# A change to a kernel

A Trainium2 kernel in raw Bass. Each change is traced through the code before it is run; then its result is given, and at the end why.

## The kernel

This version passes the check below. Parts that the changes do not touch are left out, as marked.

~~~python
from contextlib import ExitStack
import concourse.bass as bass
from concourse import mybir
ALU = mybir.AluOpType
ACT = mybir.ActivationFunctionType
AX = mybir.AxisListType
F32 = mybir.dt.float32
BF16 = mybir.dt.bfloat16
I32 = mybir.dt.int32
U32 = mybir.dt.uint32
ds = bass.ds
SP, PE = mybir.EngineType.SP, mybir.EngineType.PE
P = 128
MASKED = -1e30
EPS = 1e-5
SATURATED = 16.6355
UNROLL = 4
def bass_adaln_attention_moe(nc, x, wq, wk, wv, wo, gate_w, w_gate, w_up, w_down, ws_gate, ws_up,
                             ws_down, cond, w_mod, out):
    B, T, D = x.shape
    NE, _, M = w_gate.shape
    H, SINKS, WINDOW = 16, 4, 128
    DH = D // H
    SCALE = DH ** -0.5
    TOPK, ROUTE_SCALE = 2, 2.5
    C = D // P
    CH = H // C
    HG = H // 4
    TPB = T // P
    TILES = B * TPB
    GROUP = 4
    GPB = TPB // GROUP
    CAP = B * T // P + 1
    MAX_TILES = (B * T * TOPK - NE) // P + NE
    MAX_TILES += -MAX_TILES % UNROLL
    MIN_TILES = B * T * TOPK // P
    SURE = MIN_TILES + UNROLL
    SPARE = SURE + 2 * UNROLL - MIN_TILES
    TABLE = MAX_TILES + UNROLL
    ROWS = (NE * CAP + SPARE) * P
    NB = B * SINKS
    DA = DH + 1
    DX = D + 2
    NPAD = NE + SPARE
    HALVES = B * GPB
    SEG = HALVES * NE
    PER_HALF = GROUP * P * TOPK // P
    ROUND = 2.0 ** 23
    NR = NE + 2 * M
    assert WINDOW == P and D == 2 * P and M == P and H * SINKS == 64
    with ExitStack() as ctx:
        def sb(name, shape, dt=F32):
            return ctx.enter_context(nc.sbuf_tensor(name, shape, dt))
        def sem(name):
            return ctx.enter_context(nc.semaphore(name))
        slots = nc.dram_tensor("slots", (ROWS, DX), F32, kind="Internal").ap()
        ys = nc.dram_tensor("ys", (TOPK * B * T + NPAD * P, D), F32, kind="Internal").ap()
        mod_rows_out = nc.dram_tensor("mod_rows_out", (B, 4 * D), F32, kind="Internal").ap()
        bank = [ctx.enter_context(nc.psum_tensor(f"bank{i}", [P, 512], F32)) for i in range(8)]
# ... lines 60 to 99 left out
        GA, SB_, CB, GB = range(4)
        NORMED = slice(0, 2), slice(2, TPB - 1), slice(TPB - 1, TPB)
# ... lines 102 to 104 left out
        def norm_no(b, n):
            return norms.index(f"{n}{b}") + 1
        PT_BANK = 6, 6, 4, 6, 5
# ... lines 108 to 178 left out
        seg_end = table_mem[3][:, 0:SEG]
# ... lines 180 to 185 left out
        n_fours = sb("n_fours", [1, 2])
        silu_first = sb("silu_first", [1, 1])
        tab = sb("tab", [1, 2 * TABLE], I32)
        misc = sb("misc", [1, NE + 1], I32)
# ... lines 190 to 193 left out
        PAIR = 2
        PAIRS = TILES // PAIR
        AHEAD = 2 * (HALVES - 2)
        got_mem = [h_flat[:, n * 1024:(n + 1) * 1024] for n in range(2)]
        got_mem += [wmod_flat[:, n * 1024:(n + 1) * 1024] for n in range(3)] + [pt_flat[:, 1024:2048]]
        RING = len(got_mem)
        got_mem = [got_mem[p % RING] for p in range(AHEAD)]
        got_mem += [w_gu[:, n * 1024:(n + 1) * 1024] for n in range(PAIRS - AHEAD)]
        got_pair = [m.rearrange("p (t n d) -> p t n d", t=PAIR, n=TOPK) for m in got_mem]
        LAG = 2 * UNROLL
        def half_loaded(h):
            return (h + 1) * PER_HALF + NE
        def weigh_at(t):
            d, odd = divmod(t - half_loaded(0) - LAG - 2, 2)
            return d if d >= 0 and not odd and d < TILES else None
        def first_bank(d):
            return bank[4] if d < HEAD else bank[d % 2]
        HEAD = sum(weigh_at(t) is not None for t in range(SURE))
        names = """
# ... lines 213 to 221 left out
        rank_read slots_ready
        cnt_ps seg_ready seg_ps tb tables waited_apart e_ready part_ready both_ready gated_ready out_ready saved
        """.split()
        S = {n: sem(n) for n in names}
        ld_x = [sem(f"ld_x{b}") for b in range(B)]
# ... lines 227 to 230 left out
            y_out""".split()]
        scattered = [sem(f"scattered{j}") for j in range(0, TPB, 2)]
        got_in = [sem(f"got_in{r}") for r in range(RING)]
        got_last = ld_x[0:PAIR]
        def got(d, n):
            return got_pair[d // PAIR][:, d % PAIR, n, :]
        def xcols(t):
            return xs[:, ds(t * D, D)]
        def mbc(b, kind, n=1):
            return mod_bc[:, ds(b * (4 * D) + kind * D, n * D)]
        class Chain:
            def __init__(self, eng, s, i=0, per=0, at=0):
                self.eng, self.s, self.i, self.per, self.n = eng, s, i, per, at
            def done(self, ins, alone=False):
                ins.then_inc(self.s, 1)
                self.n += 1
                wait = wait_apart if alone else type(self.eng).wait_ge
                wait(self.eng, self.s, self.i * self.per + self.n)
        def wait_apart(eng, s, value):
            eng.wait_ge(s, value)
            if not isinstance(value, int):
                eng.sem_inc(S["waited_apart"], 1)
        def row_col(t):
            return t if t < SURE - 1 else SURE + t % UNROLL
        def pad_rows(j):
            return pads[:, 2 * j:2 * j + DX]
        def pad_experts(eng, engine, first):
            rows = nc.values_load_multi_w_load_instructions(
                misc[0:1, first:first + NE // 2], (engine,), min_val=0, max_val=ROWS - P,
                skip_runtime_bounds_check_because="a count of at most all tokens, on its expert's first row")[1]
            for j, row in enumerate(rows):
                eng.dma_start(slots[ds(row, P), :], pad_rows(first + j)).then_inc(S["pad_dmas"], 16)
        def tile_count(eng):
            last4 = eng.value_load(misc[0:1, NE:NE + 1], min_val=SURE // UNROLL,
                                   max_val=MAX_TILES // UNROLL - 1)
            return last4, eng.snap(last4 + 1)
        def table(engine, first, n, top):
            return nc.values_load_multi_w_load_instructions(
                tab[0:1, ds(first, n)], (engine,), min_val=0, max_val=top,
                skip_runtime_bounds_check_because="the experts' numbers and tiles are clamped where the table is made")[1]
        block = ctx.enter_context(nc.Block())
        @block.sync
        def _(sp):
# ... lines 274 to 284 left out
            for b in range(B):
                dst = xs[:, b * TPB * D:(b + 1) * TPB * D].rearrange("p (j d) -> p j d", d=D)
                sp.dma_start(dst, x[b].rearrange("(j p) d -> p j d", p=P)).then_inc(ld_x[b], 16)
                if b == 0:
                    sp.dma_start(w_route[:, :, NE:NE + M], chunks(ws_gate)).then_inc(S["ld_ws"], 16)
# ... lines 290 to 298 left out
            for b in range(B):
                sp.wait_ge(ld_x[b], 16)
                j = b * TPB + TPB - 2
                sp.dma_start(xs[P - SINKS:P, j * D:(j + 1) * D],
# ... lines 303 to 311 left out
            for s in range(SPARE):
                r = (NE * CAP + s) * P
                sp.dma_start(slots[r:r + P, :], pad_rows(NE + s)).then_inc(S["pad_dmas"], 16)
            sp.wait_ge(S["tables"], 1)
            pad_experts(sp, SP, 0)
            sp.wait_ge(S["tables"], 2)
            last4, fours = tile_count(sp)
            sp.wait_ge(S["pad_dmas"], 16 * (SPARE + NE))
            for s in scattered:
                sp.wait_ge(s, 2 * 16 * TOPK * B)
            def load(row, k):
                sp.dma_start(xt[:, k, :], slots[ds(row, P), :]).then_inc(xt_in[k], 16)
            def load_rows(p):
                t = p * PAIR
                sp.dma_start(got_pair[p], ys[t * TOPK * P:(t + PAIR) * TOPK * P, :]
                             .rearrange("(t p n) d -> p t n d", t=PAIR, n=TOPK)).then_inc(got_in[p % RING], 16)
            def save(t, n):
                sp.wait_ge(S["out_ready"], t + n)
                b, j = divmod(t, TPB)
                sp.dma_start(out[b, j * P:(j + n) * P, :].rearrange("(t p) d -> p t d", p=P),
                             xs[:, t * D:(t + n) * D].rearrange("p (t d) -> p t d", d=D)).then_inc(S["saved"], 16)
            def half_done(h):
                for k in range(UNROLL):
                    sp.wait_ge(y_out[k], half_loaded(h) // UNROLL * 16)
            for t in range(SURE + UNROLL):
                k, n = t % UNROLL, t // UNROLL
                if k == 0:
                    rows = table(SP, TABLE + t, UNROLL, ROWS - P)
                if n > 0:
                    sp.wait_ge(ex_tr_ps[k], n)
                    sp.wait_ge(row_ready[k], n)
                load(rows[k], k)
                h, at = divmod(t - half_loaded(0) - LAG, PER_HALF)
                if 0 <= h < HALVES - 3 and at < 2:
                    if at == 0:
                        half_done(h)
                    load_rows(2 * h + at)
                h = h - 2
                if h >= 0 and at == 0:
                    save(h * GROUP, GROUP)
            h = HALVES - 3
            half_done(h)
            load_rows(2 * h)
            load_rows(2 * h + 1)
            with sp.Fori(SURE // UNROLL, fours) as u:
                rows = table(SP, u * UNROLL + TABLE + UNROLL, UNROLL, ROWS - P)
                n = sp.snap(u + 1)
                for k in range(UNROLL):
                    wait_apart(sp, ex_tr_ps[k], n)
                    wait_apart(sp, row_ready[k], n)
                    load(rows[k], k)
            for k in range(UNROLL):
                wait_apart(sp, y_out[k], fours * 16)
                wait_apart(sp, xt_in[k], fours * 16 + 16)
            for p in range(AHEAD, PAIRS - 1):
                load_rows(p)
            p = PAIRS - 1
            for i in range(PAIR):
                t = p * PAIR + i
                sp.dma_start(got_pair[p][:, i], ys[t * TOPK * P:(t + 1) * TOPK * P, :]
                             .rearrange("(p n) d -> p n d", n=TOPK)).then_inc(got_last[i], 16)
            for t in range(HALVES // 2 * GROUP - GROUP, TILES - GROUP, GROUP):
                save(t, GROUP)
            for t in range(TILES - GROUP, TILES):
                save(t, 1)
            sp.wait_ge(S["saved"], 16 * (HALVES - 1 + GROUP))
        @block.gpsimd
        def _(pool):
            c = Chain(pool, S["const"])
# ... lines 381 to 433 left out
            def rsqrt(b, n, r):
                pool.wait_ge(S["ln_veps"], norm_no(b, n))
                pool.tensor_tensor(rstd[:, r], veps[:, r], minus_half[:, r], ALU.pow).then_inc(S["ln_rstd"], 1)
            def scatter(j):
                for k in range(TOPK):
                    pool.indirect_dma_start(
                        out=slots, out_offset=bass.IndirectOffsetOnAxis(ap=slot_i[:, k, j:j + 1], axis=0),
                        in_=h_sb[:, j, :], in_offset=None).then_inc(scattered[j // 2], 16)
            def norms_ahead(b):
                pool.wait_ge(S["ln_veps"], norm_no(b, "a"))
                pool.tensor_tensor(at_rs[:, 1:2], at_rs[:, 0:1], minus_half[:, 0:1], ALU.pow)\
                    .then_inc(S["ln_rstd"], 1)
                rsqrt(b, 0, NORMED[0])
# ... lines 447 to 468 left out
            pool.wait_ge(S["slots_ready"], B * GPB)
            for j in range(GROUP, TPB):
                scatter(j)
            pool.wait_ge(S["tables"], 2)
            last4, fours = tile_count(pool)
            def put(col, k):
                pool.indirect_dma_start(out=ys, out_offset=bass.IndirectOffsetOnAxis(ap=row_i[:, col:col + 1], axis=0),
                                        in_=y_sb[:, k, :], in_offset=None).then_inc(y_out[k], 16)
            def add_out(d):
                pool.wait_ge(S["gated_ready"], d + 1)
                pool.tensor_tensor(xcols(d), xcols(d), got(d, 0), ALU.add).then_inc(S["out_ready"], 1)
# ... lines 480 to 482 left out
                d = weigh_at(t - 2)
                if d is not None:
                    add_out(d)
            with pool.Fori(SURE // UNROLL, fours) as u:
                n = pool.snap(u + 1)
                for k in range(UNROLL):
                    wait_apart(pool, ex_y_sb[k], n)
# ... lines 490 to 493 left out
        def _(act):
# ... lines 495 to 512 left out
            def tanh(b, j):
                act.wait_ge(S["gu_ps"], b * TPB + j)
                act.activation(sg[:, (j - 1) % UNROLL, :], bank[1][:, NE:NE + M], ACT.Tanh, scale=0.5)\
                    .then_inc(S["tanh_ready"], 1)
            def act_copy(b, j):
                act.wait_ge(S["aps_ready"], b * TPB + j - 1)
                copy(act_t[:, (j - 2) % UNROLL, :], bank[2][:, 0:P]).then_inc(S["act_t_sb"], 1)
            def h_copy(b, j):
                act.wait_ge(S["tr_ps"], b * TPB + j + 1)
                copy(ht[:, j % UNROLL, :, :].rearrange("p c n -> p (c n)"), bank[0][:, 0:D]).then_inc(S["tr_sb"], 1)
            def at_exp(b, g):
                act.wait_ge(S["at_sub"], b * (HG + 1) + g + 1)
                if g == HG:
                    act.activation(p_sink[:], p_sink[:], ACT.Exp, scale=SCALE).then_inc(S["at_exp"], 1)
                    return
                for i in range(4):
                    h = 4 * g + i
                    last = act.activation(p_win[:, h, :], bank[4 + g % 2][:, i * P:(i + 1) * P], ACT.Exp, scale=SCALE,
                                          bias=less_max[:, h:h + 1])
                last.then_inc(S["at_exp"], 1)
            def at_probs(b, g):
                act.wait_ge(S["at_pt"], b * (HG + 1) + g + 1)
                if g < HG:
                    copy(pt_win[:, 4 * g:4 * g + 4, :].rearrange("p h n -> p (h n)"), bank[PT_BANK[g]][:])\
                        .then_inc(S["at_pts"], 1)
                else:
                    copy(pt_sink[:], bank[PT_BANK[g]][0:H * SINKS, 0:P]).then_inc(S["at_pts"], 1)
            def second_keys(b, heads):
                for i in heads:
                    last = act.activation(kt_bd[:, 1, i, :], bank[4][:, 2 * P:3 * P], ACT.Copy,
                                          scale=own_rows[:, i:i + 1])
                if i == CH - 1:
                    last.then_inc(S["at_qs"], 1)
# ... lines 546 to 594 left out
            act_copy(B, 1)
            act.wait_ge(S["tables"], 1)
            pad_experts(act, mybir.EngineType.Activation, NE // 2)
            act.activation(e_neg[:], val_all[:].rearrange("p k t -> p (k t)"), ACT.Exp, scale=-1.0)\
                .then_inc(S["e_ready"], 1)
            act.activation(silu_first[:], ones_row[0:1, 0:1], ACT.Silu)
            act.wait_ge(S["tables"], 2)
            last4, fours = tile_count(act)
            def ex_h(k, n):
                act.wait_ge(ex_tr_ps[k], n)
                copy(ht[:, k, :, :].rearrange("p c n -> p (c n)"), bank[k % 2][:, 0:D]).then_inc(ex_ht[k], 1)
            def ex_weights(k, e):
                copy(w_now[:, k % 2, :, :], w_gu[:].rearrange("p (c n) -> p c n", c=C)[:, :, ds(e, 2 * M)])\
                    .then_inc(ex_w[k], 1)
            def ex_s(k, n):
                act.wait_ge(ex_gu_ps[k], n)
                act.activation(sg[:, k, :], bank[2 + k % 2][:, 0:P], ACT.Silu).then_inc(ex_silu[k], 1)
            def weigh(d):
                p, i = divmod(d, PAIR)
                if p < PAIRS - 1:
                    act.wait_ge(got_in[p % RING], 16 * (p // RING + 1))
                else:
                    act.wait_ge(got_last[i], 2 * 16)
                if d > 0:
                    act.wait_ge(S["both_ready"], d if d < HEAD else d - 1)
                act.activation(first_bank(d)[:, 0:D], got(d, 0), ACT.Copy, scale=w_tok[:, d:d + 1])\
                    .then_inc(S["part_ready"], 1)
            act.wait_ge(S["ld_exp"], 16 * (2 * C + 1))
            ACTE = mybir.EngineType.Activation
# ... lines 624 to 626 left out
            for t in range(SURE):
                k, n = t % UNROLL, t // UNROLL + 1
                if k == UNROLL - 1:
                    e = table(ACTE, t + 1, UNROLL, (NE - 1) * 2 * M)
                ex_weights((k + 1) % UNROLL, e[(k + 1) % UNROLL])
                ex_h((k + 1) % UNROLL, n if k < UNROLL - 1 else n + 1)
                ex_s(k, n)
                d = weigh_at(t)
                if d is not None:
                    weigh(d)
            with act.Fori(SURE // UNROLL, fours) as u:
                e = table(ACTE, u * UNROLL + 1, UNROLL, (NE - 1) * 2 * M)
                n = act.snap(u + 1)
                for k in range(UNROLL - 1):
                    ex_weights(k + 1, e[k])
                    ex_h(k + 1, n)
                    ex_s(k, n)
                ex_weights(0, e[UNROLL - 1])
                ex_h(0, n + 1)
                ex_s(UNROLL - 1, n)
            wait_apart(act, ex_ht[0], fours + 1)
            for d in range(HEAD, TILES):
                weigh(d)
        @block.tensor
        def _(pe):
            mm = nc.tensor.matmul
            def transpose(o, i):
                n = i.shape[0]
                return nc.tensor.transpose(o, i, ident[0:n, 0:n])
            def at_tr(b):
                pe.wait_ge(S["at_xn"], b + 1)
                for k in range(C):
                    last = transpose(bank[7][:, k * P:(k + 1) * P], at_xn_sb[:, k * P:(k + 1) * P])
                last.then_inc(S["at_xnt"], 1)
# ... lines 661 to 738 left out
            def at_qkv(b):
                pe.wait_ge(S["at_h"], b * C + C)
                for w, c, o, s in ((wk_sb, 0, bank[5][:, 0:P], "at_k"), (wq_sb, 0, bank[4][:, 0:P], None),
                                   (wq_sb, 1, bank[4][:, P:2 * P], None), (wk_sb, 1, bank[4][:, 2 * P:3 * P], "at_q")):
                    for k in range(C):
                        last = mm(o, w[:, k, c * P:(c + 1) * P], at_ht[:, k, :], start=(k == 0), stop=(k == C - 1))
                    if s:
                        last.then_inc(S[s], 1)
                for k in range(C):
                    last = mm(bank[6][:, 0:D], at_ht[:, k, :], wv_sb[:, k, :], start=(k == 0), stop=(k == C - 1))
                last.then_inc(S["at_v"], 1)
            def at_sinks(b):
                pe.wait_ge(S["at_qs"], b * 2 + 1)
                for c in range(C):
                    last = mm(bank[7][:, c * CH * SINKS:(c + 1) * CH * SINKS], qt[:, c, :],
                              sink_kt[:, c, :, ds(b * SINKS, SINKS)], start=True, stop=True)
                last.then_inc(S["at_log"], 1)
            def at_logits(b, g):
                o = bank[4 + g % 2][:]
                if g >= 2:
                    pe.wait_ge(S["at_exp"], b * (HG + 1) + g - 1)
                if g == 0:
                    pe.wait_ge(S["at_ks"], b + 1)
                    pe.wait_ge(S["at_qs"], b * 2 + 2)
                mm(o, ident_b[:], causal_b[:].unsqueeze(1).to_broadcast([P, 4, P]), start=True, stop=False,
                   skip_group_check=True)
                c, i = divmod(4 * g, CH)
                mm(o, qt[:, c, :], kt_bd[:, c, i:i + 4, :].rearrange("p i n -> p (i n)"), start=False, stop=True,
                   skip_group_check=True).then_inc(S["at_log"], 1)
            def at_probs_t(b, g):
                (wait_apart if g == HG else type(pe).wait_ge)(pe, S["at_exp"], b * (HG + 1) + g + 1)
                if g in (1, 3):
                    pe.wait_ge(S["at_pts"], b * (HG + 1) + (g + 1) // 2)
                if g == HG:
                    transpose(bank[PT_BANK[g]][0:H * SINKS, 0:P], p_sink[:].rearrange("q h k -> q (h k)"))\
                        .then_inc(S["at_pt"], 1)
                    return
                for i in range(4):
                    last = transpose(bank[PT_BANK[g]][:, i * P:(i + 1) * P], p_win[:, 4 * g + i, :])
                last.then_inc(S["at_pt"], 1)
            def at_values(b):
                wait_apart(pe, S["at_pts"], b * (HG + 1) + HG + 1)
                mm(bank[7][:, 0:H * DA], pt_sink[:], sink_v[:, ds(b * (H * DA), H * DA)], start=True, stop=False,
                   skip_group_check=True)
                for h in range(H):
                    last = mm(bank[7][:, h * DA:(h + 1) * DA], pt_win[:, h, :], v_aug[:, h, :], start=False,
                              stop=(h == H - 1), skip_group_check=True)
                last.then_inc(S["at_o"], 1)
            def at_out_t(b):
                pe.wait_ge(S["at_on"], b + 1)
                for k in range(C):
                    last = transpose(bank[6][:, k * P:(k + 1) * P],
                                     o_n[:].rearrange("q h s -> q (h s)")[:, k * P:(k + 1) * P])
                last.then_inc(S["at_ot"], 1)
            def at_project(b):
                pe.wait_ge(S["at_ots"], b + 1)
                for k in range(C):
                    last = mm(bank[5][:, 0:D], o_t[:, k, :], wo_sb[:, k, :], start=(k == 0), stop=(k == C - 1))
                last.then_inc(S["at_out"], 1)
            def tr(b, j):
                pe.wait_ge(S["h_ready"], b * TPB + j + 1)
                for k in range(C):
                    last = transpose(bank[0][:, k * P:(k + 1) * P], h_sb[:, j, k * P:(k + 1) * P])
                last.then_inc(S["tr_ps"], 1)
            def gate_up(b, j, first=False):
                pe.wait_ge(S["tr_sb"], b * TPB + j)
                if not first or j >= 2:
                    pe.wait_ge(S["act_ready"], b * TPB + j - 1)
                    pe.wait_ge(S["lg_ready"], b * TPB + j - 1)
                for k in range(C):
                    last = mm(bank[1][:, 0:NR], ht[:, (j - 1) % UNROLL, k, :], w_route[:, k, :],
                              start=(k == 0), stop=(k == C - 1))
                last.then_inc(S["gu_ps"], 1)
            def act_tr(b, j, first=False):
                pe.wait_ge(S["act_ready"], b * TPB + j - 1)
                if not first or j >= 3:
                    pe.wait_ge(S["act_t_sb"], b * TPB + j - 2)
                transpose(bank[2][:, 0:P], act_sb[:, (j - 2) % UNROLL, :]).then_inc(S["aps_ready"], 1)
            def down(b, j, first=False):
                pe.wait_ge(S["act_t_sb"], b * TPB + j - 2)
                if j == 3:
                    pe.wait_ge(S["wsd_ready"], b + 1)
                if not first or j >= 4:
                    pe.wait_ge(S["y_added"], b * TPB + j - 3)
                if j == 2 or j == GROUP + 2:
                    pe.wait_ge(S["rank_read"], b * GPB + j // GROUP)
                mm(bank[3][:, 0:D], act_t[:, (j - 3) % UNROLL, :], wsd_gated[:], start=True, stop=True)\
                    .then_inc(S["y_ps"], 1)
# ... lines 827 to 905 left out
            pe.wait_ge(S["rt_ch"], RT_CH * GPB * B - AFTER_COUNTED)
            mm(bank[0][:, 0:SEG], ones_b[:], counted_b[:, 1:, :].rearrange("p l e -> p (l e)"), start=True, stop=True)\
                .then_inc(S["cnt_ps"], 1)
            down(B, 2)
            pe.wait_ge(S["seg_ready"], 1)
            mm(bank[4][:, 0:2 * P], ones_b[:], seg_diag[:].rearrange("p n t -> p (n t)"), start=True, stop=True)\
                .then_inc(S["seg_ps"], 1)
            pe.wait_ge(S["tables"], 2)
            pe.wait_ge(S["ld_exp"], 16 * (2 * C + 1))
            last4, fours = tile_count(pe)
            def ex_tr(k, n):
                pe.wait_ge(xt_in[k], n * 16)
                for c in range(C):
                    last = transpose(bank[k % 2][:, c * P:(c + 1) * P], xt[:, k, c * P:(c + 1) * P])
                last.then_inc(ex_tr_ps[k], 1)
            def ex_gu(k, n):
                pe.wait_ge(ex_ht[k], n)
                for half in range(2):
                    for c in range(C):
                        last = mm(bank[2 + k % 2][:, half * P:(half + 1) * P],
                                  w_now[:, k % 2, c, half * M:(half + 1) * M],
                                  ht[:, k, c, :], start=(c == 0), stop=(c == C - 1))
                last.then_inc(ex_gu_ps[k], 1)
            def ex_dn(k, e, n):
                pe.wait_ge(ex_act_sb[k], n)
                mm(bank[6 + k % 2][:, 0:D], act_t[:, k, :], w_dn[:, ds(e, D)], start=True, stop=True)\
                    .then_inc(ex_y_ps[k], 1)
            e = table(PE, 0, UNROLL, (NE - 1) * 2 * M)
            ex_tr(0, 1)
            for t in range(SURE):
                k, n = t % UNROLL, t // UNROLL + 1
                ex_tr((k + 1) % UNROLL, n if k < UNROLL - 1 else n + 1)
                if t == 1:
                    pe.wait_ge(S["y_added"], TILES)
                ex_gu(k, n)
                if t >= 1:
                    ex_dn((k - 1) % UNROLL, e[(k - 1) % UNROLL], n if k >= 1 else n - 1)
                if k == 0 and t > 0:
                    e = table(PE, t, UNROLL, (NE - 1) * 2 * M)
            with pe.Fori(SURE // UNROLL, fours) as u:
                e = table(PE, u * UNROLL - 1, UNROLL + 1, (NE - 1) * 2 * M)
                n = pe.snap(u + 1)
                for k in range(UNROLL):
                    ex_tr((k + 1) % UNROLL, n if k < UNROLL - 1 else n + 1)
                    ex_gu(k, n)
                    ex_dn((k - 1) % UNROLL, e[k], n if k >= 1 else u)
            e = table(PE, last4 * UNROLL + UNROLL - 1, 1, (NE - 1) * 2 * M)
            ex_dn(UNROLL - 1, e[0], fours)
        @block.vector
        def _(dve):
# ... lines 956 to 958 left out
            def at_norm(b, at):
                at.done(v.bn_stats(at_stats[:], xcols(b * TPB + TPB - 1)), alone=True)
                at.done(v.bn_aggr(at_mv[:], at_stats[:]))
                v.tensor_scalar(at_rs[:, 0:1], at_mv[:, 1:2], EPS, None, ALU.add).then_inc(S["ln_veps"], 1)
            def at_xn(b):
                dve.wait_ge(S["ln_rstd"], norm_no(b, "a"))
                v.tensor_scalar(at_xn_sb[:], xcols(b * TPB + TPB - 1), at_mv[:, 0:1], at_rs[:, 1:2], ALU.subtract,
                                ALU.mult).then_inc(S["at_xn"], 1)
            def at_modulate(b):
                dve.wait_ge(S["at_xnt"], b + 1)
                for k in range(C):
                    v.tensor_scalar(at_ht[:, k, :], bank[7][:, k * P:(k + 1) * P],
                                    mod_col[:, ds(b + (C + k) * B, 1)], mod_col[:, ds(b + k * B, 1)],
                                    ALU.mult, ALU.add).then_inc(S["at_h"], 1)
            def at_keys(b):
                dve.wait_ge(S["at_k"], b + 1)
                v.tensor_tensor(kt_bd[:, 0, :, :], bank[5][:, 0:P].unsqueeze(1).to_broadcast([P, CH, P]),
                                own_rows[:].unsqueeze(2).to_broadcast([P, CH, P]), ALU.mult).then_inc(S["at_ks"], 1)
            def at_sink_max(b, at):
                dve.wait_ge(S["at_log"], b * (HG + 1) + 1)
                at.done(v.tensor_reduce(m_sink[:], ls, AX.X, ALU.max))
            def at_less_max(b, g, at):
                dve.wait_ge(S["at_log"], b * (HG + 1) + g + 2)
                hs = slice(4 * g, 4 * g + 4)
                at.done(v.tensor_reduce(m_win[:, hs], lws[g], AX.X, ALU.max))
                at.done(v.tensor_tensor(m_all[:, hs], m_win[:, hs], m_sink[:, hs], ALU.max))
                v.tensor_scalar(less_max[:, hs], m_all[:, hs], -SCALE, None, ALU.mult).then_inc(S["at_sub"], 1)
            def at_sinks_less_max(b):
                v.tensor_tensor(p_sink[:], ls, m_all[:].unsqueeze(2).to_broadcast([P, H, SINKS]), ALU.subtract)\
                    .then_inc(S["at_sub"], 1)
            def at_normalise(b, at):
                dve.wait_ge(S["at_o"], b + 1)
                ob = bank[7][:, 0:H * DA].rearrange("q (h s) -> q h s", h=H)
                at.done(v.reciprocal(rden[:], ob[:, :, DH]))
                v.tensor_tensor(o_n[:], ob[:, :, 0:DH], rden[:].unsqueeze(2).to_broadcast([P, H, DH]), ALU.mult)\
                    .then_inc(S["at_on"], 1)
            def at_add(b, at):
                dve.wait_ge(S["at_out"], b + 1)
                at.done(v.tensor_tensor(o_g[:], bank[5][:, 0:D], mbc(b, GA), ALU.mult))
                tail = xcols(b * TPB + TPB - 1)
                v.tensor_tensor(tail, tail, o_g[:], ALU.add).then_inc(S["at_x"], 1)
            def norm_stats(b, n, ln):
                r = range(TPB)[NORMED[n]]
                for j in r:
                    v.bn_stats(st[:, j, :], xcols(b * TPB + j)).then_inc(S["ln_ch"], 1)
                    ln.n += 1
                dve.wait_ge(S["ln_ch"], ln.n)
                for j in r:
                    v.bn_aggr(mv[:, j, :], st[:, j, :]).then_inc(S["ln_ch"], 1)
                    ln.n += 1
                dve.wait_ge(S["ln_ch"], ln.n)
                v.tensor_scalar(veps[:, NORMED[n]], mv[:, NORMED[n], 1], EPS, None, ALU.add)\
                    .then_inc(S["ln_veps"], 1)
            def h_tile(b, j, first):
                dve.wait_ge(S["ln_rstd"], norm_no(b, 0 if j < 2 else 1 if j < TPB - 1 else 2))
                v.scalar_tensor_tensor(centred[:, j % 2, :], xcols(b * TPB + j), mv[:, j, 0:1], mbc(b, CB),
                                       ALU.subtract, ALU.mult).then_inc(S["h_cent"], 1)
                if not first:
                    dve.wait_ge(scattered[j // 2], b * (2 * 16 * TOPK))
                wait_apart(dve, S["h_cent"], b * TPB + j + 1)
                v.scalar_tensor_tensor(h_sb[:, j, 0:D], centred[:, j % 2, :], rstd[:, j:j + 1], mbc(b, SB_),
                                       ALU.mult, ALU.add).then_inc(S["h_ready"], 1)
            def activation(b, j):
                k = (j - 1) % TPB
                dve.wait_ge(S["tanh_ready"], b * TPB + j)
                v.scalar_tensor_tensor(act_sb[:, k % UNROLL, :], sg[:, k % UNROLL, :], 1.0, bank[1][:, NE + M:NR],
                                       ALU.add, ALU.mult).then_inc(S["act_ch"], 1)
                v.tensor_scalar(logit[:, k, :], bank[1][:, 0:NE], SATURATED, None, ALU.min)\
                    .then_inc(S["lg_ready"], 1)
                wait_apart(dve, S["act_ch"], b * TPB + j)
                v.scalar_tensor_tensor(act_sb[:, k % UNROLL, :], bank[1][:, NE:NE + M], 0.5,
                                       act_sb[:, k % UNROLL, :], ALU.mult, ALU.mult).then_inc(S["act_ready"], 1)
                wait_apart(dve, S["lg_ready"], b * TPB + j)
                v.max(top_v[:, k, :], logit[:, k, :]).then_inc(S["top_ch"], 1)
                wait_apart(dve, S["top_ch"], b * (2 * TPB) + 2 * j - 1)
                v.max_index(top_i[:, k, :], top_v[:, k, :], logit[:, k, :]).then_inc(S["top_ch"], 1)
            def add_y(b, j):
                dve.wait_ge(S["y_ps"], b * TPB + j - 2)
                x = xcols(b * TPB + j - 3)
                v.tensor_tensor(x, x, bank[3][:, 0:D], ALU.add).then_inc(S["y_added"], 1)
# ... lines 1039 to 1061 left out
                def count():
                    rt.done(v.tensor_tensor(counted_b[:, half + 1, :], counted_b[:, half, :], mask_sum[:], ALU.add))
# ... lines 1064 to 1072 left out
            def placed(b, j, rt):
                g = 1 if j == 1 else 0
                dve.wait_ge(S["rank_read"], b * GPB + 1 - g)
                for n in range(TOPK):
                    rt.done(v.tensor_tensor(at_place[:, n, :, :], place[:], hot[:, n, :, :], ALU.mult))
                rt.done(v.tensor_reduce(slot_f[:], at_place[:], AX.X, ALU.add))
                r = slice(g * GROUP, (g + 1) * GROUP)
                v.tensor_copy(slot_i[:, :, r], slot_f[:]).then_inc(S["slots_ready"], 1)
# ... lines 1081 to 1166 left out
            for b in range(B):
# ... lines 1168 to 1202 left out
                if b + 1 < B:
                    dve.wait_ge(ld_x[b + 1], 16)
                    at_norm(b + 1, at)
                    norm_stats(b + 1, 0, ln)
# ... lines 1207 to 1237 left out
            v.tensor_tensor(misc[:, 0:NE], bank[0][0:1, SEG - NE:SEG], expert_row[0:1, :], ALU.add)\
                .then_inc(S["tables"], 1)
            v.memset(seg_k[:, 0:NE], 0.0).then_inc(S["tb"], 1)
            tb.n += 1
# ... lines 1242 to 1245 left out
            tb.done(v.tensor_tensor_scan(seg_end, ones_row[:], seg_n, 0.0, ALU.mult, ALU.add))
            v.tensor_scalar(seg_at[:, SEG:], seg_end[:, SEG - 1:], -1.0, None, ALU.mult).then_inc(S["tb"], 1)
            tb.n += 1
            tb.done(v.tensor_tensor(seg_at[:, 0:SEG], seg_k[:, NE:], seg_end, ALU.subtract))
# ... lines 1250 to 1255 left out
            v.tensor_copy(seg_val[:, 0:1], seg_sum[:, 0:1]).then_inc(S["tb"], 1)
            tb.n += 1
            tb.done(v.scalar_tensor_tensor(seg_val[:, 1:2], seg_sum[:, 1:2], tile_no[:], seg_at[:, 0:1], ALU.add,
                                           ALU.add))
            v.tensor_tensor(seg_diag[:], ident[:].unsqueeze(1).to_broadcast([P, 2, P]),
                            seg_val[:].unsqueeze(2).to_broadcast([P, 2, P]), ALU.mult).then_inc(S["seg_ready"], 1)
            tb.done(v.tensor_scalar(n_fours[:, 0:1], seg_end[0:1, SEG - 1:], 1.0 / UNROLL, -2.5 / UNROLL, ALU.mult,
                                    ALU.add))
            tb.done(v.tensor_scalar(n_fours[:, 1:2], n_fours[:, 0:1], ROUND, None, ALU.add))
            tb.done(v.tensor_scalar(misc[:, NE:NE + 1], n_fours[:, 1:2], -ROUND, float(SURE // UNROLL), ALU.add,
                                    ALU.max))
            add_y(B, 1)
            dve.wait_ge(S["seg_ps"], 1)
            tb.done(v.tensor_copy(tile_e[:], bank[4][:, 0:TABLE]))
            v.tensor_scalar(tab[:, 0:TABLE], bank[4][0:1, 0:TABLE], NE - 1.0, 2.0 * M, ALU.min, ALU.mult)\
# ... lines 1271 to 1273 left out
                                           bank[4][0:1, P:P + TABLE], ALU.mult, ALU.add))
            v.tensor_scalar(tab[:, TABLE:2 * TABLE], seg_n[0:1, 0:TABLE], float(P), None, ALU.mult)\
                .then_inc(S["tables"], 1)
            add_y(B, 2)
            def token_weights():
                dve.wait_ge(S["e_ready"], 1)
                sc = score[:].rearrange("p k t -> p (k t)")
                tb.done(v.tensor_scalar(e_neg[:], e_neg[:], 1.0, None, ALU.add))
                tb.done(v.reciprocal(sc, e_neg[:]))
                tb.done(v.tensor_tensor(total[:], score[:, 0, :], score[:, 1, :], ALU.add))
                tb.done(v.tensor_scalar(total[:], total[:], 1e-20, None, ALU.add))
                tb.done(v.reciprocal(total[:], total[:]))
                for n in range(TOPK):
                    tb.done(v.scalar_tensor_tensor(w_tok[:, n * TILES:(n + 1) * TILES], score[:, n, :], ROUTE_SCALE,
                                                  total[:], ALU.mult, ALU.mult))
            dve.wait_ge(S["tables"], 2)
            last4, fours = tile_count(dve)
            def ex_act(k, n):
                dve.wait_ge(ex_silu[k], n)
                v.tensor_tensor(act_t[:, k, :], bank[2 + k % 2][:, P:2 * P], sg[:, k, :], ALU.mult)\
                    .then_inc(ex_act_sb[k], 1)
            def ex_y(k, n, stored):
                dve.wait_ge(ex_y_ps[k], n)
                if stored is not None:
                    dve.wait_ge(y_out[k], stored * 16)
                v.tensor_copy(y_sb[:, k, :], bank[6 + k % 2][:, 0:D]).then_inc(ex_y_sb[k], 1)
            def rows(t, col, k, n):
                dve.wait_ge(xt_in[k], n * 16)
                v.scalar_tensor_tensor(row_i[:, col:col + 1], xt[:, k, D + 1:DX], tile_e[:, ds(t, 1)],
                                       xt[:, k, D:D + 1], ALU.not_equal, ALU.add).then_inc(row_ready[k], 1)
            def both(d):
                dve.wait_ge(S["part_ready"], d + 1)
                v.scalar_tensor_tensor(bank[5][:, d % 2 * D:(d % 2 + 1) * D], got(d, 1), w_tok[:, d + TILES:d + TILES + 1],
                                       first_bank(d)[:, 0:D], ALU.mult, ALU.add).then_inc(S["both_ready"], 1)
            def gated(d):
                dve.wait_ge(S["both_ready"], d + 1)
                v.tensor_tensor(got(d, 0), bank[5][:, d % 2 * D:(d % 2 + 1) * D], mbc(d // TPB, GB), ALU.mult)\
                    .then_inc(S["gated_ready"], 1)
# ... lines 1312 to 1321 left out
                    gated(weigh_at(t - 1))
                if t == UNROLL:
                    token_weights()
            with dve.Fori(SURE // UNROLL, fours) as u:
                n = dve.snap(u + 1)
                for k in range(UNROLL):
                    ex_y((k - 2) % UNROLL, n if k >= 2 else u, u if k >= 2 else u - 1)
                    ex_act(k, n)
                    before = (k - 1) % UNROLL
                    wait_apart(dve, y_out[before], (u if k > 0 else u - 1) * 16)
                    rows(u * UNROLL + k - 1, row_col(SURE + before), before, n if k > 0 else u)
            ex_y(UNROLL - 2, fours, last4)
            wait_apart(dve, y_out[UNROLL - 1], last4 * 16)
            rows(last4 * UNROLL + UNROLL - 1, row_col(SURE + UNROLL - 1), UNROLL - 1, fours)
            ex_y(UNROLL - 1, fours, last4)
# ... lines 1337 to 1339 left out
N_CONST = 32
RT_CH = 11
AFTER_COUNTED = 3
_INS = ["L0_attn_x", "L0_attn_Wq", "L0_attn_Wk", "L0_attn_Wv", "L0_attn_Wo", "L0_ffn_gate_w", "L0_ffn_w_gate",
        "L0_ffn_w_up", "L0_ffn_w_down", "L0_ffn_ws_gate", "L0_ffn_ws_up", "L0_ffn_ws_down", "L0_c", "L0_wmod"]
_OUTS = [((4, 1024, 256), "float32")]
def kernel(**inputs):
# ... lines 1347 to 1352 left out
    for name in _INS:
        a = _np.ascontiguousarray(inputs[name])
        arrays[f"in_{name}_dram"] = a
        args.append(nc.dram_tensor(f"in_{name}_dram", a.shape, _mybir.dt.from_np(a.dtype), kind="ExternalInput").ap())
    for i, (shape, dtype) in enumerate(_OUTS):
        dt = _mybir.dt.from_np(_np.dtype(dtype))
        args.append(nc.dram_tensor(f"out_{i}_dram", shape, dt, kind="ExternalOutput").ap())
# ... lines 1360 to 1364 left out
~~~

## The check

Each version is built for the chip and then run in the instruction-level simulator with its race detector on. The run must end, and the outputs must be finite and agree with the reference within bounds. A version can fail by a data race, a semaphore race, a deadlock, NaN or inf, wrong values, a read of memory that it has not written, or a refusal by the build. The simulator fills memory that was never written with NaN and refuses most reads of bytes that still belong to an earlier tile. The race detector takes semaphore waits and drains, with what follows from them, as order. Queue order serves between TensorE's matmuls and transposes, except in the row-tile case below; on another engine it does not order a compute instruction's write after an earlier compute instruction's read, whatever the distance. It also counts as data races, when nothing orders them, two engines on one PSUM bank and 32-partition quadrant, reads included; two matmuls from different row tiles of one tiling mode into one bank and quadrant; and two Pool instructions in which different Q7 cores both read or both write the same 16 partitions, the cores being counted from each operand's start partition. A wait on an engine's compute instruction covers its earlier compute instructions. Most reads of SBUF or PSUM bytes last written under another tensor's name are refused, padding included.

## Change 1, to the kernel above

~~~diff
--- before.py
+++ after.py
@@ -206,6 +206,7 @@
         def weigh_at(t):
             d, odd = divmod(t - half_loaded(0) - LAG - 2, 2)
             return d if d >= 0 and not odd and d < TILES else None
+        KEEP = half_loaded(0) + 2 * LAG + UNROLL
         def first_bank(d):
             return bank[4] if d < HEAD else bank[d % 2]
         HEAD = sum(weigh_at(t) is not None for t in range(SURE))
@@ -231,7 +232,6 @@
             y_out""".split()]
         scattered = [sem(f"scattered{j}") for j in range(0, TPB, 2)]
         got_in = [sem(f"got_in{r}") for r in range(RING)]
-        got_last = ld_x[0:PAIR]
         def got(d, n):
             return got_pair[d // PAIR][:, d % PAIR, n, :]
         def xcols(t):
@@ -261,6 +261,7 @@
             for j, row in enumerate(rows):
                 eng.dma_start(slots[ds(row, P), :], pad_rows(first + j)).then_inc(S["pad_dmas"], 16)
         def tile_count(eng):
+            eng.wait_ge(S["tables"], 3)
             last4 = eng.value_load(misc[0:1, NE:NE + 1], min_val=SURE // UNROLL,
                                    max_val=MAX_TILES // UNROLL - 1)
             return last4, eng.snap(last4 + 1)
@@ -315,16 +316,12 @@
             sp.wait_ge(S["tables"], 1)
             pad_experts(sp, SP, 0)
             sp.wait_ge(S["tables"], 2)
-            last4, fours = tile_count(sp)
-            sp.wait_ge(S["pad_dmas"], 16 * (SPARE + NE))
-            for s in scattered:
-                sp.wait_ge(s, 2 * 16 * TOPK * B)
             def load(row, k):
                 sp.dma_start(xt[:, k, :], slots[ds(row, P), :]).then_inc(xt_in[k], 16)
-            def load_rows(p):
-                t = p * PAIR
-                sp.dma_start(got_pair[p], ys[t * TOPK * P:(t + PAIR) * TOPK * P, :]
-                             .rearrange("(t p n) d -> p t n d", t=PAIR, n=TOPK)).then_inc(got_in[p % RING], 16)
+            def load_rows(d):
+                p, i = divmod(d, PAIR)
+                sp.dma_start(got_pair[p][:, i], ys[d * TOPK * P:(d + 1) * TOPK * P, :]
+                             .rearrange("(p n) d -> p n d", n=TOPK)).then_inc(got_in[p % RING], 16)
             def save(t, n):
                 sp.wait_ge(S["out_ready"], t + n)
                 b, j = divmod(t, TPB)
@@ -333,48 +330,52 @@
             def half_done(h):
                 for k in range(UNROLL):
                     sp.wait_ge(y_out[k], half_loaded(h) // UNROLL * 16)
-            for t in range(SURE + UNROLL):
+            loaded = kept = 0
+            for t in range(SURE):
                 k, n = t % UNROLL, t // UNROLL
                 if k == 0:
                     rows = table(SP, TABLE + t, UNROLL, ROWS - P)
+                if t == 0:
+                    sp.wait_ge(S["pad_dmas"], 16 * (SPARE + NE))
+                    for s in scattered:
+                        sp.wait_ge(s, 2 * 16 * TOPK * B)
                 if n > 0:
                     sp.wait_ge(ex_tr_ps[k], n)
                     sp.wait_ge(row_ready[k], n)
                 load(rows[k], k)
-                h, at = divmod(t - half_loaded(0) - LAG, PER_HALF)
-                if 0 <= h < HALVES - 3 and at < 2:
-                    if at == 0:
-                        half_done(h)
-                    load_rows(2 * h + at)
-                h = h - 2
-                if h >= 0 and at == 0:
-                    save(h * GROUP, GROUP)
-            h = HALVES - 3
-            half_done(h)
-            load_rows(2 * h)
-            load_rows(2 * h + 1)
+                if weigh_at(t + 1) is not None:
+                    if loaded % GROUP == 0:
+                        half_done(loaded // GROUP)
+                    load_rows(loaded)
+                    loaded += 1
+                if t >= KEEP and (t - KEEP) % 2 == 0:
+                    save(kept, 1)
+                    kept += 1
+                if t == SURE - UNROLL:
+                    last4, fours = tile_count(sp)
             with sp.Fori(SURE // UNROLL, fours) as u:
-                rows = table(SP, u * UNROLL + TABLE + UNROLL, UNROLL, ROWS - P)
-                n = sp.snap(u + 1)
+                rows = table(SP, u * UNROLL + TABLE, UNROLL, ROWS - P)
                 for k in range(UNROLL):
-                    wait_apart(sp, ex_tr_ps[k], n)
-                    wait_apart(sp, row_ready[k], n)
+                    wait_apart(sp, ex_tr_ps[k], u)
+                    wait_apart(sp, row_ready[k], u)
                     load(rows[k], k)
+            for d in range(loaded, AHEAD * PAIR):
+                if d % GROUP == 0:
+                    half_done(d // GROUP)
+                load_rows(d)
+            for t in range(kept, loaded // GROUP * GROUP):
+                save(t, 1)
+                kept += 1
             for k in range(UNROLL):
                 wait_apart(sp, y_out[k], fours * 16)
-                wait_apart(sp, xt_in[k], fours * 16 + 16)
-            for p in range(AHEAD, PAIRS - 1):
-                load_rows(p)
-            p = PAIRS - 1
-            for i in range(PAIR):
-                t = p * PAIR + i
-                sp.dma_start(got_pair[p][:, i], ys[t * TOPK * P:(t + 1) * TOPK * P, :]
-                             .rearrange("(p n) d -> p n d", n=TOPK)).then_inc(got_last[i], 16)
-            for t in range(HALVES // 2 * GROUP - GROUP, TILES - GROUP, GROUP):
-                save(t, GROUP)
+                wait_apart(sp, xt_in[k], fours * 16)
+            for d in range(AHEAD * PAIR, TILES):
+                load_rows(d)
+            for t in range(kept, TILES - GROUP, PAIR):
+                save(t, PAIR)
             for t in range(TILES - GROUP, TILES):
                 save(t, 1)
-            sp.wait_ge(S["saved"], 16 * (HALVES - 1 + GROUP))
+            sp.wait_ge(S["saved"], 16 * (kept + (TILES - GROUP - kept) // PAIR + GROUP))
         @block.gpsimd
         def _(pool):
             c = Chain(pool, S["const"])
@@ -469,8 +470,6 @@
             pool.wait_ge(S["slots_ready"], B * GPB)
             for j in range(GROUP, TPB):
                 scatter(j)
-            pool.wait_ge(S["tables"], 2)
-            last4, fours = tile_count(pool)
             def put(col, k):
                 pool.indirect_dma_start(out=ys, out_offset=bass.IndirectOffsetOnAxis(ap=row_i[:, col:col + 1], axis=0),
                                         in_=y_sb[:, k, :], in_offset=None).then_inc(y_out[k], 16)
@@ -483,6 +482,8 @@
                 d = weigh_at(t - 2)
                 if d is not None:
                     add_out(d)
+                if t == SURE - UNROLL:
+                    last4, fours = tile_count(pool)
             with pool.Fori(SURE // UNROLL, fours) as u:
                 n = pool.snap(u + 1)
                 for k in range(UNROLL):
@@ -599,7 +600,6 @@
                 .then_inc(S["e_ready"], 1)
             act.activation(silu_first[:], ones_row[0:1, 0:1], ACT.Silu)
             act.wait_ge(S["tables"], 2)
-            last4, fours = tile_count(act)
             def ex_h(k, n):
                 act.wait_ge(ex_tr_ps[k], n)
                 copy(ht[:, k, :, :].rearrange("p c n -> p (c n)"), bank[k % 2][:, 0:D]).then_inc(ex_ht[k], 1)
@@ -610,11 +610,8 @@
                 act.wait_ge(ex_gu_ps[k], n)
                 act.activation(sg[:, k, :], bank[2 + k % 2][:, 0:P], ACT.Silu).then_inc(ex_silu[k], 1)
             def weigh(d):
-                p, i = divmod(d, PAIR)
-                if p < PAIRS - 1:
-                    act.wait_ge(got_in[p % RING], 16 * (p // RING + 1))
-                else:
-                    act.wait_ge(got_last[i], 2 * 16)
+                p = d // PAIR
+                act.wait_ge(got_in[p % RING], 16 * PAIR * (p // RING + 1))
                 if d > 0:
                     act.wait_ge(S["both_ready"], d if d < HEAD else d - 1)
                 act.activation(first_bank(d)[:, 0:D], got(d, 0), ACT.Copy, scale=w_tok[:, d:d + 1])\
@@ -629,22 +626,26 @@
                 if k == UNROLL - 1:
                     e = table(ACTE, t + 1, UNROLL, (NE - 1) * 2 * M)
                 ex_weights((k + 1) % UNROLL, e[(k + 1) % UNROLL])
-                ex_h((k + 1) % UNROLL, n if k < UNROLL - 1 else n + 1)
+                if t < SURE - 1:
+                    ex_h((k + 1) % UNROLL, n if k < UNROLL - 1 else n + 1)
                 ex_s(k, n)
                 d = weigh_at(t)
                 if d is not None:
                     weigh(d)
+                if t == SURE - UNROLL:
+                    last4, fours = tile_count(act)
             with act.Fori(SURE // UNROLL, fours) as u:
                 e = table(ACTE, u * UNROLL + 1, UNROLL, (NE - 1) * 2 * M)
                 n = act.snap(u + 1)
+                ex_h(0, n)
                 for k in range(UNROLL - 1):
                     ex_weights(k + 1, e[k])
                     ex_h(k + 1, n)
                     ex_s(k, n)
                 ex_weights(0, e[UNROLL - 1])
-                ex_h(0, n + 1)
                 ex_s(UNROLL - 1, n)
-            wait_apart(act, ex_ht[0], fours + 1)
+            for k in (UNROLL - 2, UNROLL - 1):
+                wait_apart(act, ex_ht[k], fours)
             for d in range(HEAD, TILES):
                 weigh(d)
         @block.tensor
@@ -906,13 +907,12 @@
             pe.wait_ge(S["rt_ch"], RT_CH * GPB * B - AFTER_COUNTED)
             mm(bank[0][:, 0:SEG], ones_b[:], counted_b[:, 1:, :].rearrange("p l e -> p (l e)"), start=True, stop=True)\
                 .then_inc(S["cnt_ps"], 1)
-            down(B, 2)
             pe.wait_ge(S["seg_ready"], 1)
             mm(bank[4][:, 0:2 * P], ones_b[:], seg_diag[:].rearrange("p n t -> p (n t)"), start=True, stop=True)\
                 .then_inc(S["seg_ps"], 1)
+            down(B, 2)
             pe.wait_ge(S["tables"], 2)
             pe.wait_ge(S["ld_exp"], 16 * (2 * C + 1))
-            last4, fours = tile_count(pe)
             def ex_tr(k, n):
                 pe.wait_ge(xt_in[k], n * 16)
                 for c in range(C):
@@ -934,7 +934,8 @@
             ex_tr(0, 1)
             for t in range(SURE):
                 k, n = t % UNROLL, t // UNROLL + 1
-                ex_tr((k + 1) % UNROLL, n if k < UNROLL - 1 else n + 1)
+                if t < SURE - 1:
+                    ex_tr((k + 1) % UNROLL, n if k < UNROLL - 1 else n + 1)
                 if t == 1:
                     pe.wait_ge(S["y_added"], TILES)
                 ex_gu(k, n)
@@ -942,13 +943,19 @@
                     ex_dn((k - 1) % UNROLL, e[(k - 1) % UNROLL], n if k >= 1 else n - 1)
                 if k == 0 and t > 0:
                     e = table(PE, t, UNROLL, (NE - 1) * 2 * M)
+                if t == SURE - UNROLL:
+                    last4, fours = tile_count(pe)
             with pe.Fori(SURE // UNROLL, fours) as u:
                 e = table(PE, u * UNROLL - 1, UNROLL + 1, (NE - 1) * 2 * M)
                 n = pe.snap(u + 1)
+                ex_tr(0, n)
+                ex_dn(UNROLL - 1, e[0], u)
                 for k in range(UNROLL):
-                    ex_tr((k + 1) % UNROLL, n if k < UNROLL - 1 else n + 1)
+                    if k < UNROLL - 1:
+                        ex_tr(k + 1, n)
                     ex_gu(k, n)
-                    ex_dn((k - 1) % UNROLL, e[k], n if k >= 1 else u)
+                    if k >= 1:
+                        ex_dn(k - 1, e[k], n)
             e = table(PE, last4 * UNROLL + UNROLL - 1, 1, (NE - 1) * 2 * M)
             ex_dn(UNROLL - 1, e[0], fours)
         @block.vector
@@ -1259,12 +1266,6 @@
                                            ALU.add))
             v.tensor_tensor(seg_diag[:], ident[:].unsqueeze(1).to_broadcast([P, 2, P]),
                             seg_val[:].unsqueeze(2).to_broadcast([P, 2, P]), ALU.mult).then_inc(S["seg_ready"], 1)
-            tb.done(v.tensor_scalar(n_fours[:, 0:1], seg_end[0:1, SEG - 1:], 1.0 / UNROLL, -2.5 / UNROLL, ALU.mult,
-                                    ALU.add))
-            tb.done(v.tensor_scalar(n_fours[:, 1:2], n_fours[:, 0:1], ROUND, None, ALU.add))
-            tb.done(v.tensor_scalar(misc[:, NE:NE + 1], n_fours[:, 1:2], -ROUND, float(SURE // UNROLL), ALU.add,
-                                    ALU.max))
-            add_y(B, 1)
             dve.wait_ge(S["seg_ps"], 1)
             tb.done(v.tensor_copy(tile_e[:], bank[4][:, 0:TABLE]))
             v.tensor_scalar(tab[:, 0:TABLE], bank[4][0:1, 0:TABLE], NE - 1.0, 2.0 * M, ALU.min, ALU.mult)\
@@ -1274,7 +1275,13 @@
                                            bank[4][0:1, P:P + TABLE], ALU.mult, ALU.add))
             v.tensor_scalar(tab[:, TABLE:2 * TABLE], seg_n[0:1, 0:TABLE], float(P), None, ALU.mult)\
                 .then_inc(S["tables"], 1)
+            add_y(B, 1)
             add_y(B, 2)
+            tb.done(v.tensor_scalar(n_fours[:, 0:1], seg_end[0:1, SEG - 1:], 1.0 / UNROLL, -2.5 / UNROLL, ALU.mult,
+                                    ALU.add))
+            tb.done(v.tensor_scalar(n_fours[:, 1:2], n_fours[:, 0:1], ROUND, None, ALU.add))
+            v.tensor_scalar(misc[:, NE:NE + 1], n_fours[:, 1:2], -ROUND, float(SURE // UNROLL), ALU.add, ALU.max)\
+                .then_inc(S["tables"], 1)
             def token_weights():
                 dve.wait_ge(S["e_ready"], 1)
                 sc = score[:].rearrange("p k t -> p (k t)")
@@ -1286,8 +1293,6 @@
                 for n in range(TOPK):
                     tb.done(v.scalar_tensor_tensor(w_tok[:, n * TILES:(n + 1) * TILES], score[:, n, :], ROUTE_SCALE,
                                                   total[:], ALU.mult, ALU.mult))
-            dve.wait_ge(S["tables"], 2)
-            last4, fours = tile_count(dve)
             def ex_act(k, n):
                 dve.wait_ge(ex_silu[k], n)
                 v.tensor_tensor(act_t[:, k, :], bank[2 + k % 2][:, P:2 * P], sg[:, k, :], ALU.mult)\
@@ -1322,6 +1327,8 @@
                     gated(weigh_at(t - 1))
                 if t == UNROLL:
                     token_weights()
+                if t == SURE - UNROLL:
+                    last4, fours = tile_count(dve)
             with dve.Fori(SURE // UNROLL, fours) as u:
                 n = dve.snap(u + 1)
                 for k in range(UNROLL):
~~~

### Trace

**Step 1. Hunks in order.**
- Adds `KEEP`, deletes `got_last`. The last pair's loads move from `ld_x[0:2]` to `got_in`.
- `tile_count` waits `tables` >= 3 and moves to `t == SURE - UNROLL` on every engine.
- SP: `load_rows(d)` loads one tile. The lookahead load of `xt`, the `got_in` increments and the save schedule change.
- Pool: `tile_count` is moved.
- ACT: `weigh` waits `16 * PAIR * (p // RING + 1)`, and `ex_h(0)` moves to the head of the loop.
- PE: `down(B, 2)` goes after `seg_ps`; `ex_tr(0)` and `ex_dn(3)` open each loop trip.
- DVE: `add_y(B, 1)` and the `n_fours` chain move later, and `misc[:, NE]` increments `tables` to 3.

**Step 2. Constants.** B=4, T=1024, D=256, TPB=8, TILES=32, HALVES=8, PER_HALF=8, RING=6, PAIRS=16, AHEAD=12. NE is not printed. The old save count is 7 + 4 (`HALVES - 1 + GROUP`), and its tail starts at tile 12, which is 4 half saves, so the old loop over t < 72 saved exactly 3 halves. With h = (t - half_loaded(0) - 8) // 8 - 2, three saves need half_loaded(0) from 24 to 31, which NE=16 gives (24). NE=8 would give four saves. `seg_n[0:1, 0:TABLE]` also fits SEG=128 better than 64. So MAX_TILES=80, SURE=68, TABLE=84, SPARE=12. `weigh_at(t)` is (t-34)/2, so HEAD=17 (t=34 to 66).

**Step 3. PE and DVE order before the experts.** Can moving `down(B, 2)` or `add_y(B, 1)` deadlock? `down(B, 2)` waits `y_added` >= 31, which `add_y(B, 1)` supplies. DVE reaches that after `seg_ps` >= 1, and PE now issues that matmul before `down(B, 2)`. `add_y(B, 1)` waits `y_ps` >= 31 from the earlier `down(B, 1)`. No cycle. The PE wait `tables` >= 2 follows, and DVE increments 2 before its `add_y(B, 1)`.

**Step 4. Third `tables` increment.** Each link of the `n_fours` chain uses `tb.done`, and the last writes `misc[:, NE]` with the increment. `tile_count` waits 3 on every engine. `seg_end` is read later than before. Lines 1271 to 1273 are left out, but the printed writers of `tab`, `tile_e` and `misc` do not touch `seg_end`.

**Step 5. PE loop against ACT.** At u=17, n=18, `ex_tr(0, 18)` makes tile 68, the eighteenth in slot 0. It writes bank 0, last read by `ex_h(2)`, and PE's `ex_gu(2)` waited `ex_ht[2]`. `ex_dn(3, e[0], 17)` takes tile 67's entry at `u * UNROLL - 1` and waits `ex_act_sb[3]`. DVE issues `ex_act(3)` after `ex_y(1)` read bank 7, so that bank is free. `ex_gu(0)` writes bank 2 after `ex_dn(2)` waited `ex_act_sb[2]`. ACT skips `ex_h` at t=67, then runs `ex_h(0, 18)`; PE issues `ex_tr(0)` before blocking on `ex_dn(3)`. No cycle. `w_now[:, 0]` is overwritten after `ex_s(2)`, which waited for the matmuls reading it.

**Step 6. SP expert loads.** Before tile 68, SP waits `ex_tr_ps[0]` >= 17 and `row_ready[0]` >= 17: tile 64 has been transposed and its row numbers made. The table offset `u * UNROLL + TABLE` matches. Slot k receives `fours` loads, agreeing with `xt_in` >= `fours * 16`.

**Step 7. Does a wait on a whole pair block?** `weigh(0)` at ACT t=34 needs 32 on `got_in[0]`: SP loads tiles 0 and 1 at t=33 and t=35. ACT at t=34 has already handled `ex_h` of tile 35, and SP's `load_rows(1)` follows its load of 35 with no `half_done`. `weigh(16)` at t=66 needs loads 16 and 17, issued at t=65 and t=67. SP's t=67 load needs slot 3's tile 63 only. The save at t=66 is tile 11, whose `add_out` is at Pool t=58. No cycle.

**Step 8. Ring data.** Does a load overwrite a pair still read? `load_rows(d)` at t=33+2d follows a save that waited `out_ready` >= d-5; it needs d-11. After the SP loop, loads 18 to 23 run with `out_ready` >= 12 known, and tile 23 replaces tile 11, needing exactly 12. Tiles 24 to 31 land in `w_gu`; `y_out[3]` >= `fours * 16` follows ACT's last `ex_s(3)`, issued after its last `ex_weights`. The bytes are safe.

**Step 9. Ring semaphores.** Are increments ordered with waits as each `got_in` is reused? In the SP loop 18 tiles are loaded (0 to 17), leaving `loaded` = 18. Loads 18 to 23 follow the loop, then saves 12 to 15 (`out_ready` up to 16), then `y_out` and `xt_in`, then loads 24 to 31.
- `got_in[0]`: pair 12 follows pair 6 (tiles 12, 13), weighed before `out_ready` 16. Ordered.
- `got_in[1]`: pair 13 follows pair 7 (tiles 14, 15). Ordered.
- `got_in[2]`: pair 14 follows pair 8 (tiles 16, 17). `weigh(16)` waited 64 at ACT t=66, before the expert work that `y_out` covers. Ordered.
- `got_in[3]`: pair 15 follows pair 9 (tiles 18, 19). `weigh(18)` and `weigh(19)` lie in `for d in range(HEAD, TILES)`, after ACT's loop, waiting 64.

**Step 10. Following `got_in[3]`.** After pair 3 it holds 32. Tiles 18 and 19 add 32, and tiles 30 and 31 add 32 more. Does SP wait for anything showing that 18 and 19 landed before issuing 30? Its waits are `half_done(5)`, `out_ready` <= 16, `y_out` and `xt_in`. None comes after `weigh(18)` or after those two loads. Thus 16 from tile 18, 15 from tile 19 and 1 from tile 30 also meet 64. The Trainium skill's page "DMA: Bandwidth & Descriptors" says intermediate counts from DMAs sharing a semaphore do not show which data landed, and same-queue issue does not order completion. The previous version put pair 15 on `got_last`, separate semaphores, so this overlap did not exist.

**Step 11. Remaining.** The saved total is 16 + (28-16)/2 + 4 = 26 DMAs: 12 in the loop, 4 after it, 6 pairs, 4 singles. It agrees with the final wait.

**Step 12. Weighing.** Buffers, banks and counts close. The unordered increments of `got_in[3]` by tiles 30 and 31 against ACT's wait for 64 remain, and the missing order holds on every schedule even if the values happen to be right. The forecast is a semaphore race.

Verdict before the run: it fails with a semaphore race (chance of passing: 7 in 100).

### Result

The version failed with a semaphore race.

~~~text
SemaphoreRace: SP (I-970) increments semaphore 252:got_in3 from 64 to 80 and is not ordered after Activation (I-3062)'s wait for it >= 64, which can be met by SP (I-926) (incremented it to 48), SP (I-927) (incremented it to 64) and also by SP (I-927) (incremented it to 64) and this update: on hardware the wait may pass after either.
~~~

## Trying a fix

Steps 9 and 10 found this fault: I-926 and I-927 are tiles 18 and 19 (to 48 and 64), I-970 is tile 30 (to 80), and Activation's I-3062 is the wait in `weigh(18)` or `weigh(19)`. SP must see `got_in[3]` at 64 before reusing it.

~~~diff
--- before.py
+++ after.py
@@ -371,4 +371,7 @@
                 wait_apart(sp, xt_in[k], fours * 16)
             for d in range(AHEAD * PAIR, TILES):
+                p, i = divmod(d, PAIR)
+                if i == 0:
+                    sp.wait_ge(got_in[p % RING], 16 * PAIR * (p // RING))
                 load_rows(d)
             for t in range(kept, TILES - GROUP, PAIR):
~~~

Pairs 12 to 15 each wait for 64 on their own `got_in`, so tiles 30 and 31 increment only after the 64 that `weigh(18)` and `weigh(19)` count is complete. An increment ordered after the counted ones is safe. The four full increments come from loads SP has already issued, which need nothing later, so no deadlock follows. Buffers and the saved total stay unchanged. A later fault in the tail could have been hidden, but none is visible. Chance of passing: 88 in 100.

The patched version passed the check.

The run confirms that the message is gone and that the passing check showed no second fault; the patched version was not run on a chip. The patch cures the fault. It gives up only a possible overlap: tile 30 is not issued before tiles 18 and 19 have landed. For pairs 12 to 14 the wait adds nothing, since earlier waits already gave that order. A separate semaphore for pair 15 would be another place to mend.

## Why change 1 failed

The rule that decides the case shows in the message: a wait for a count is unsafe when an increment it did not count is ordered neither after that wait nor after the increments it counted, and the count can also be met by that increment in place of one of them. In the passing kernel pair 15 counted on `got_last`, so nothing later could meet pair 9's wait. The patch supplies the second kind of order, through SP's own wait. Without either, a chip could read tile 19 before it lands (not run).

The trace in hindsight. The forecast of the trace was right, and for the reported cause. Step 10 decided it.

Step 2 is false in "starts at tile 12, which is 4 half saves": with GROUP=4, tile 12 follows 3 half saves. Its conclusion of exactly 3 and NE=16 stands, and HEAD=17 with it; NE is inferred, since its value is not printed.

Step 9 closes `got_in[2]` with `weigh(16)` but leaves out `weigh(17)`, which waits for the same 64 after the loop. That reuse is safe all the same: tiles 28 and 29 increment after `weigh(16)` has seen 64, and so after every increment that `weigh(17)` counts. The patched version also has SP wait for that 64 before it issues tile 28.

Step 4 notes left-out lines 1271 to 1273.

To carry over. When a change moves DMA increments onto a ring of semaphores, check for each reuse that the issuing queue has waited for something that follows either the consumer's wait on the previous use or the full increments which that wait counts; a wait that follows neither does not supply that order.
